# A change to a kernel

A Trainium2 kernel in Tile for eight cores. Each change is traced through the code before it is run; then its result is given, and at the end why.

## The inputs

From the reference program:

~~~python
kernel_name = 'mk_macaron_d1_jaxref_r4_fe6fb5'
~~~

The reference program's inputs, by name, type and shape, before any split over the cores:

~~~text
L0_attn_u: bfloat16 [2, 1024, 512]
L0_attn_W_in: bfloat16 [2320, 512]
L0_attn_conv_w: bfloat16 [1280, 1, 4]
L0_attn_conv_b: bfloat16 [1280]
L0_attn_dt_bias: bfloat16 [16]
L0_attn_A_log: bfloat16 [16]
L0_attn_D: bfloat16 [16]
L0_attn_norm_w: bfloat16 [1024]
L0_attn_W_out: bfloat16 [512, 1024]
L0_ffn_W_router: bfloat16 [512, 8]
L0_ffn_We_gate: bfloat16 [8, 512, 352]
L0_ffn_We_up: bfloat16 [8, 512, 352]
L0_ffn_We_down: bfloat16 [8, 352, 512]
L0_ffn_Ws_gate: bfloat16 [512, 704]
L0_ffn_Ws_up: bfloat16 [512, 704]
L0_ffn_Ws_down: bfloat16 [704, 512]
~~~

## The kernel

This version passes the check below. Parts that the changes do not touch are left out, as marked.

~~~python
import contextlib
import numpy as np
import ml_dtypes
import concourse.bass as bass
import concourse.tile as tile
from concourse import mybir
# ... lines 7 to 12 stand in the diff
NE, DE, DS, D = 8, 352, 704, 512
HALO = 4
CAP = 96
EC = 3
T1 = 256 + HALO
GROUPS = [list(range(8))]
def input_shard_spec():
    return {}
def kernel(tc, ins, outs):
    nc = tc.nc
    out = outs[0]
    u = ins["L0_attn_u"][:, :, :].rearrange("b s d -> (b s) d")
# ... lines 25 to 38 stand in the diff
        q = r % 4
        msk[r * P:(r + 1) * P, 0] = 0.0 if q == 0 else 1.0
        for k in range(3):
            msk[r * P:(r + 1) * P, 1 + k] = 1.0 if k < q else 0.0
        msk[r * P:(r + 1) * P, 4] = i < 64
        msk[r * P:(r + 1) * P, 5] = i >= 64
    msk_d = nc.inline_tensor(msk, name="msk")
    pid = nc.partition_id()
    with tc.sbuf_pool(name="w", bufs=1) as W, \
            tc.sbuf_pool(name="a", bufs=1) as A, \
            tc.psum_pool(name="ps", bufs=4) as PS:
        def wk(shape, dt=F32):
            return PS.tile(shape, dt, tag="wk", name="wk")
        def acc(shape, dt=F32):
            return PS.tile(shape, dt, tag="acc", name="acc")
        def warm(n):
            pw_ = wk([P, P])
            for _ in range(n):
                tc.keep_in_program_order(nc.tensor.matmul(pw_[:], lhsT=ident, rhs=ident, start=True, stop=True))
        stage = contextlib.ExitStack()
        L2 = stage.enter_context(tc.sbuf_pool(name="l2", bufs=1))
        f1s = contextlib.ExitStack()
        F1 = f1s.enter_context(tc.sbuf_pool(name="f1", bufs=1))
        H1 = f1s.enter_context(tc.sbuf_pool(name="h1", bufs=3))
        x_h = F1.tile([HALO, D], BF, name="x_h")
        x_m = F1.tile([P, 2, D], BF, name="x_m")
# ... lines 65 to 76 stand in the diff
        su = W.tile([P, 4, DS], BF, name="su")
        sd = W.tile([P, 6, D], BF, name="sd")
        eg = W.tile([P, 4, NE * DE + 32], BF, name="eg")
        eu = W.tile([P, 4, NE * DE + 32], BF, name="eu")
        ed = W.tile([P, NE * EC, D], BF, name="ed")
        nc.vector.memset(eg[:, :, NE * DE:], 0.0)
        nc.vector.memset(eu[:, :, NE * DE:], 0.0)
        wsg = ins["L0_ffn_Ws_gate"][:, :].rearrange("(k p) h -> p k h", p=P)
        wsu = ins["L0_ffn_Ws_up"][:, :].rearrange("(k p) h -> p k h", p=P)
        for a0, a1 in ((0, 256), (256, DS)):
            nc.sync.dma_start(out=sg[:, :, a0:a1], in_=wsg[:, :, a0:a1])
            nc.sync.dma_start(out=su[:, :, a0:a1], in_=wsu[:, :, a0:a1])
# ... lines 89 to 93 left out
        winT = W.tile([P, 4, 2320], BF, name="winT")
        woT = W.tile([P, 8, D], BF, name="woT")
        mk = W.tile([P, 6], F32, name="mk")
        cw = W.tile([P, 10, 4], BF, name="cw")
        cbias = W.tile([P, 10], BF, name="cbias")
        nw = W.tile([P, 8], BF, name="nw")
        hp = W.tile([1, 48], BF, name="hp")
        for e in range(NE):
            nc.sync.dma_start(out=eg[:, :, e * DE:(e + 1) * DE], in_=weg[e].rearrange("(k p) h -> p k h", p=P))
            nc.sync.dma_start(out=eu[:, :, e * DE:(e + 1) * DE], in_=weu[e].rearrange("(k p) h -> p k h", p=P))
            nc.sync.dma_start(out=ed[:, e * EC:e * EC + 2, :], in_=wed[e, 0:256, :].rearrange("(m p) d -> p m d", p=P))
            nc.sync.dma_start(out=ed[0:96, e * EC + 2, :], in_=wed[e, 256:352, :])
            if e == 1:
                nc.sync.dma_start(out=mk[:], in_=msk_d[bass.ds(pid * P, P), :])
# ... lines 108 to 110 left out
                for j, nm in enumerate(("L0_attn_dt_bias", "L0_attn_A_log", "L0_attn_D")):
                    nc.sync.dma_start(out=hp[:, j * 16:(j + 1) * 16], in_=ins[nm][:].rearrange("(o k) -> o k", o=1))
        for r0, r1 in ((1024, 2320), (0, 1024)):
            nc.sync.dma_start_transpose(out=winT[:, :, r0:r1], in_=W_in[r0:r1, :])
        nc.sync.dma_start_transpose(out=woT[:], in_=W_out[:, :])
        nhalf = W.tile([P, 4], F32, name="nhalf")
        nc.vector.memset(nhalf[:], -0.5)
        phase = {"load": None, "acts": []}
        def nosync(later, earlier):
            tc.add_manual_dep(later.ins, earlier.ins.name,
                              mybir.DependencyInfo(mybir.DependencyClass.NoSync, mybir.DependencyReason.DATA), reason="table set")
        def tset(name):
            ld = nc.scalar.preload_act_table_set(name)
            for a_ in phase["acts"]:
                nosync(ld, a_)
            phase["load"], phase["acts"] = ld, []
        def act(*args, **kw):
            a_ = nc.scalar.activation(*args, **kw)
            nosync(a_, phase["load"])
            phase["acts"].append(a_)
            return a_
        SILU, EXPS = "silu_and_others", "natural_log_exp_and_others"
# ... lines 133 to 145 stand in the diff
            two = F.tile([P, n, 8], F32, name="two_" + tag)
            nc.vector.memset(two[:], -3.0e38)
            for j in range(n):
                nc.vector.max(top[:, j, :], lg[:, j, :])
            ex = F.tile([P, n, NE], F32, name="ex_" + tag)
            nc.vector.tensor_tensor(ex[:], lg[:], top[:, :, 0:1].to_broadcast([P, n, NE]), OP.subtract)
            th = F.tile([P, n, NE], F32, name="th_" + tag)
            act(th[:], ex[:], AF.Tanh, scale=0.5)
            yield
            nc.vector.tensor_copy(two[:, :, 0:2], top[:, :, 0:2])
            for j in range(n):
# ... lines 157 to 163 stand in the diff
            nc.vector.scalar_tensor_tensor(ex[:], th[:], 1.0, ex[:], OP.add, OP.mult)
            sm = F.tile([P, n], F32, name="sm_" + tag)
            nc.vector.tensor_reduce(sm[:], ex[:], AX.X, OP.add)
            yield
            nc.vector.reciprocal(sm[:], sm[:])
            nc.vector.tensor_tensor(sel[:], sel[:], ex[:], OP.mult)
            if len(cmb) == 1:
                nc.vector.tensor_tensor(cmb[0][:], sel[:], sm[:, :].unsqueeze(2).to_broadcast([P, n, NE]), OP.mult)
            else:
                nc.vector.tensor_tensor(sel[:], sel[:], sm[:, :].unsqueeze(2).to_broadcast([P, n, NE]), OP.mult)
# ... lines 174 to 179 stand in the diff
            chunks.append((sg, su, m * P, w_, sd[:w_, m, :], []))
        for m in range(NE * EC):
            e, j = divmod(m, EC)
            w_ = min(P, DE - j * P)
            chunks.append((eg, eu, e * DE + j * P, w_, ed[:w_, m, :], [(0, w_, e)]))
        NCH = len(chunks)
        def ffn(H, xT, T, cbr, seq, down, hdt, late_ok=False):
            pend = []
            for item in seq:
                if callable(item):
                    item()
                    continue
                ci, (a0, a1) = item
                g_, u_, c0, w_, dw, segs = chunks[ci]
                n = a1 - a0
                pg, pu = wk([P, n]), wk([P, n])
                for k in range(4):
                    nc.tensor.matmul(pg[:w_, :], lhsT=g_[:, k, c0:c0 + w_], rhs=xT[:, k, a0:a1], start=k == 0, stop=k == 3)
                for k in range(4):
                    nc.tensor.matmul(pu[:w_, :], lhsT=u_[:, k, c0:c0 + w_], rhs=xT[:, k, a0:a1], start=k == 0, stop=k == 3)
                if late_ok and a0 == P:
                    h_ = H.tile([P, P], BF, tag=f"hl{ci}", bufs=1, name="s_")
                else:
                    h_ = H.tile([P, T], hdt if segs else BF, tag="s" if segs else "h2", name="s_")
                act(h_[:w_, :n], pg[:w_, :], AF.Silu)
                nc.vector.tensor_tensor(h_[:w_, :n], h_[:w_, :n], pu[:w_, :], OP.mult)
                if segs:
                    h2 = H.tile([P, T], BF, tag="h2", name="h2")
                    for p0, p1, e in reversed(segs):
                        nc.vector.tensor_tensor(h2[0:p1, :n], h_[0:p1, :n], cbr[0:p1, e, a0:a1], OP.mult)
                    h_ = h2
                pend.append((ci, h_, w_, dw, a0, a1))
                if len(pend) > 1:
# ... lines 213 to 231 stand in the diff
        nc.vector.memset(mv[:], 1.0)
        for j, (ap, r) in enumerate(rows1):
            st = F1.tile([P, 6], F32, name=f"st{j}")
            nc.vector.bn_stats(st[:r], ap)
            nc.vector.bn_aggr(mv[:r, j, :], st[:r])
        rs = F1.tile([P, 3], F32, name="rs")
        nc.vector.tensor_scalar_add(rs[:], mv[:, :, 1], 1e-5)
        rsqrt_pow(rs[:], rs[:], 3)
        xrT = F1.tile([P, 4, T1], BF, name="xrT")
        xT = F1.tile([P, 4, T1], BF, name="xT")
        def tp(dst, rows, tiles, T, eng):
            for hf in range(2):
                pt = wk([P, 2, T], BF)
                for kk in range(2):
                    k = hf * 2 + kk
                    for ap, (c0, n) in zip(rows, tiles):
                        nc.tensor.transpose(pt[:, kk, c0:c0 + n], ap[:n, k * P:(k + 1) * P], ident[:n, :n])
                if eng[hf] == "v":
                    nc.vector.tensor_copy(dst[:, 2 * hf:2 * hf + 2, :], pt[:])
                else:
                    nc.scalar.copy(dst[:, 2 * hf:2 * hf + 2, :], pt[:])
        nA = HALO + P
        poA = [acc([P, 2, nA]) for _ in range(2)]
        poB = acc([P, 4, P])
        zrow = F1.tile([1, 512], BF, name="zrow")
        nc.vector.memset(zrow[:], 0.0)
        for p_ in (poA[0][:], poA[1][:], poB[:]):
            n_ = p_.shape[1] * p_.shape[2]
            nc.tensor.matmul(p_.rearrange("p a b -> p (a b)"), lhsT=ones[0:1, :], rhs=zrow[:, :n_], start=True, stop=False)
        warm(12)
        tp(xrT, [ap for ap, _ in rows1], t1, T1, "aa")
        warm(8)
        xns = []
        for j, (ap, r) in enumerate(rows1):
            xn = F1.tile([P, D], BF, name=f"xn{j}")
            nc.vector.tensor_scalar(xn[:r], ap, mv[:r, j, 0:1], rs[:r, j:j + 1], OP.subtract, OP.mult)
            xns.append(xn)
        tp(xT, xns, t1, T1, "va")
        pl = wk([P, 4, NE])
        for j, (c0, r) in enumerate(t1):
            for k in range(4):
                nc.tensor.matmul(pl[:r, j, :], lhsT=xrT[:, k, c0:c0 + r], rhs=wr[:, k, :], start=k == 0, stop=k == 3)
# ... lines 274 to 280 stand in the diff
            cs = F1.tile([P, NE], F32, name="cs")
            nc.vector.tensor_copy(cs[:], pl[:, 3, :])
            nm = F1.tile([P, 3], F32, name="nm")
            nc.vector.tensor_scalar_mul(nm[:], mv[:, :, 0], -1.0)
            for j, (c0, r) in enumerate(t1):
# ... lines 286 to 292 stand in the diff
        cbf = W.tile([P, 10], F32, name="cbf")
        nwf = W.tile([P, 8], F32, name="nwf")
        identf = W.tile([P, P], F32, name="identf")
        dg = W.tile([P, 10, 4, P], BF, name="dg")
        dD = W.tile([P, 8, P], BF, name="dD")
        def to_cols(dst, src):
            v = src.rearrange("p k (j two) -> p k j two", two=2)
            nc.vector.tensor_scalar_mul(dst, v[:, :, :, 0], mk[:, 4:5])
            nc.vector.scalar_tensor_tensor(dst, v[:, :, :, 1], mk[:, 5:6], dst, OP.mult, OP.add)
        def setup():
            php = wk([P, 48])
            nc.tensor.matmul(php[:], lhsT=ones[0:1, :], rhs=hp[:], start=True, stop=True)
            nc.vector.tensor_copy(hpb[:], php[:])
            to_cols(Dcol[:], hpb[:, 32:48].unsqueeze(1))
            nc.gpsimd.tensor_copy(cwf[:], cw[:])
            nc.gpsimd.tensor_copy(cbf[:], cbias[:])
            nc.gpsimd.tensor_copy(nwf[:], nw[:])
            nc.gpsimd.tensor_copy(identf[:], ident)
            for k in (8, 0, 1, 2, 3, 4, 5, 6, 7, 9):
                for t in range(4):
                    nc.gpsimd.tensor_scalar_mul(dg[:, k, t, :], ident, cwf[:, k, t:t + 1])
            for j in range(8):
                nc.gpsimd.tensor_scalar_mul(dD[:, j, :], ident, Dcol[:, 0, j:j + 1])
# ... lines 316 to 333 stand in the diff
                    nc.tensor.matmul(poA[k // 2][:, k % 2, 0:HALO], lhsT=x_h[:, kx], rhs=ident2[:HALO, :HALO], start=False, stop=False)
                    nc.tensor.matmul(poB[:, k, :], lhsT=x_m[:, 1, kx], rhs=ident2, start=False, stop=False)
# ... lines 336 to 344 stand in the diff
        x1T, x1lo = x1HL[:, 0], x1HL[:, 1]
        def ln2_part(b):
            c0, n = (0, nA) if b == 0 else (nA, P)
            src = [poA[0][:], poA[1][:]] if b == 0 else [poB[:, 0:2, :], poB[:, 2:4, :]]
            cl = slice(c0, c0 + n)
            nc.vector.tensor_scalar_mul(x1T[:, 0:2, cl], src[0], 0.5)
            nc.scalar.mul(x1T[:, 2:4, cl], src[1], 0.5)
            pm = wk([P, n])
            for k in range(4):
                nc.tensor.matmul(pm[:], lhsT=onesd, rhs=x1T[:, k, cl], start=k == 0, stop=k == 3)
            yield
            for hf in range(2):
                ks = slice(2 * hf, 2 * hf + 2)
                nc.vector.tensor_tensor(xcs[:, 0, ks, cl], x1T[:, ks, cl], pm[:].unsqueeze(1).to_broadcast([P, 2, n]), OP.subtract)
                nc.scalar.square(xcs[:, 1, ks, cl], xcs[:, 0, ks, cl])
            yield
            pv = wk([P, 2])
            grp = [(0, HALO + b * P, P)] + ([(1, 0, HALO)] if b == 0 else [])
# ... lines 363 to 365 left out
            rv = L2.tile([P, 2], F32, name=f"rv{b}")
            if b == 0:
                nc.vector.memset(rv[:], 1.0)
            for j, t0, r in grp:
                nc.vector.tensor_scalar_add(rv[:r, j:j + 1], pv[:r, j:j + 1], 1e-5)
            ng = len(grp)
            pw = rsqrt_pow(rv[:, :ng], rv[:, :ng], ng)
            if b == 0:
                nc.vector.tensor_scalar_mul(rv[:, 1:2], rv[:, 1:2], mk[:, 0:1])
            yield
            pr = wk([P, n])
            for j, t0, r in grp:
                nc.tensor.matmul(pr[:, t0 - c0:t0 - c0 + r], lhsT=rv[:r, j:j + 1].to_broadcast([r, P]), rhs=identf[:r, :r],
                                 start=True, stop=True)
            xo = nc.vector.tensor_tensor(xn2T[:, :, cl], xcs[:, 0, :, cl], pr[:].unsqueeze(1).to_broadcast([P, 4, n]), OP.mult)
            yield pw, xo
            for hf in range(2):
                ks = slice(2 * hf, 2 * hf + 2)
# ... lines 384 to 394 stand in the diff
        tset(EXPS)
        Aneg = MB.tile([P, 16], F32, name="Aneg")
        act(Aneg[:], hpb[:, 16:32], AF.Exp)
        dts = MB.tile([P, 2, 16], F32, name="dts")
        a_bf = MB.tile([P, 2, 16], BF, name="a_bf")
        al = [MB.tile([P, 16, P], BF, name=f"al{c}", tag=f"al{c}") for c in range(2)]
        def dt_part(c):
            pdt = wk([P, 16])
            for k in range(4):
                nc.tensor.matmul(pdt[:], lhsT=xn2T[:, k, HALO + c * P:HALO + (c + 1) * P], rhs=winT[:, k, 2304:2320],
                                 start=k == 0, stop=k == 3)
            dtr = MB.tile([P, 16], F32, name=f"dtr{c}")
            nc.vector.tensor_tensor(dtr[:], pdt[:], hpb[:, 0:16], OP.add)
# ... lines 408 to 411 left out
            nc.vector.scalar_tensor_tensor(dts[:, c, :], dtr[:], 0.0, ab[:], OP.max, OP.add)
            nc.vector.scalar_tensor_tensor(a_bf[:, c, :], dts[:, c, :], -1.0, Aneg[:], OP.mult, OP.mult)
        def al_part(c):
            for hs, eng in ((slice(0, 8), nc.gpsimd), (slice(8, 16), nc.vector)):
                eng.tensor_tensor(al[c][:, hs], sgt.unsqueeze(1).to_broadcast([P, 8, P]),
                                  a_bf[:, c, hs].unsqueeze(2).to_broadcast([P, 8, P]), OP.mult)
        xbc = MB.tile([P, 10, T1], BF, name="xbc", tag="xbc")
        def in_part(b):
            cl = slice(0, nA) if b == 0 else slice(nA, T1)
            n = cl.stop - cl.start
            for gi, (k0, k1) in enumerate(((8, 10), (0, 3), (3, 6), (6, 8))):
                px = wk([P, k1 - k0, n])
# ... lines 424 to 429 left out
                else:
                    nc.scalar.copy(xbc[:, k0:k1, cl], px[:])
# ... lines 432 to 473 left out
        inc0 = cc.remote_dma_broadcast_einops(evt[:], tot[:], remote_sem=cc.sems[0], repeat="R p f -> S p R f")
# ... lines 475 to 478 left out
        for _ in range(3):
# ... lines 480 to 499 left out
        def conv(k, dst):
            pb = wk([P, 256])
# ... lines 502 to 536 left out
        for g in range(2):
            gs = slice(512 * g, 512 * (g + 1))
            for j in range(4 * g, 4 * g + 4):
                conv(j, xsT[:, j, :])
            pt = acc([P, 2, 4, P], BF)
# ... lines 542 to 546 left out
        pt = wk([P, 2, P], BF)
# ... lines 548 to 550 left out
        for g in range(2):
# ... lines 552 to 560 left out
            incs.append(cc.remote_dma_broadcast_einops(every[g][:].rearrange("p r j n -> p r (j n)"),
                                                       pay[g][:].rearrange("p j n -> p (j n)"),
                                                       remote_sem=cc.sems[1 + g], repeat="R p f -> S p R f"))
        def xd(c):
            for g in range(2):
                gs = slice(512 * g, 512 * (g + 1))
# ... lines 567 to 577 left out
        G = MB.tile([P, 2, P], BF, name="G")
# ... lines 579 to 603 left out
        yo = MB.tile([P, 8, P], BF, name="yo", tag="X0")
# ... lines 605 to 611 left out
        for c in range(2):
            cs_ = slice(c * P, (c + 1) * P)
            for g in range(2):
                gs = slice(4 * g, 4 * g + 4)
                py = acc([P, 4, P])
# ... lines 617 to 630 left out
        for c in range(2):
            pt = wk([P, 4, P])
# ... lines 633 to 649 left out
        x2 = L2.tile([P, 2, D], F32, name="x2", tag="x1z")
        def mix(c):
            cs_ = slice(c * P, (c + 1) * P)
            for g in range(2):
                gs = slice(4 * g, 4 * g + 4)
# ... lines 655 to 661 left out
        def proj(c):
# ... lines 663 to 668 left out
            nc.vector.tensor_scalar(rr[:, c:c + 1], pss[:], 1.0 / 1024, 1e-5, OP.mult, OP.add)
            rsqrt_pow(rr[:, c:c + 1], rr[:, c:c + 1], 1)
            nc.vector.scalar_tensor_tensor(x2[:, c, :], px[:], rr[:, c:c + 1], x1[:, c, :], OP.mult, OP.add)
# ... lines 672 to 679 left out
        F2 = stage.enter_context(tc.sbuf_pool(name="f2", bufs=1, reuse_waits="tile"))
        H2 = stage.enter_context(tc.sbuf_pool(name="h2", bufs=3, reuse_waits="tile"))
        t2 = [(0, P), (P, P)]
        xl3 = F2.tile([P, 4, 256], BF, name="xl3")
        x3 = L2.tile([P, 2, 1024], BF, name="x3", tag="x1HL")
        xT3 = x3[:, 0].rearrange("p (k t) -> p k t", k=4)
        xn3 = [x3[:, 1, c * D:(c + 1) * D] for c in range(2)]
        xf3 = [F2.tile([P, D], F32, name=f"xf3{c}") for c in range(2)]
        xlo = [F2.tile([P, D], BF, name=f"xlo{c}") for c in range(2)]
        def ln3_a(c):
            nc.vector.bn_stats(st3[:, c, :], x2[:, c, :])
# ... lines 691 to 693 left out
        def t3(dst, row, c, eng):
            pt = wk([P, 4, P], BF)
            for k in range(4):
                nc.tensor.transpose(pt[:, k, :], row[:, k * P:(k + 1) * P], ident)
            if eng == "v":
                nc.vector.tensor_copy(dst[:, :, c * P:(c + 1) * P], pt[:])
            else:
                nc.scalar.copy(dst[:, :, c * P:(c + 1) * P], pt[:])
        def ln3_b(c):
            nc.vector.tensor_scalar(xn3[c], x2[:, c, :], mv3[:, c, 0:1], rs3[:, c:c + 1], OP.subtract, OP.mult)
            t3(xT3, xn3[c], c, "a")
        def ln3_c(c):
# ... lines 706 to 717 stand in the diff
            yield
            ln3_c(1)
            t3(xl3, xlo[1], 1, "a")
            yield
            pl = wk([P, 2, NE])
            for j, (c0, r) in enumerate(t2):
                for hl, xx in enumerate((xT3, xl3)):
                    for k in range(4):
                        nc.tensor.matmul(pl[:, j, :], lhsT=xx[:, k, c0:c0 + P], rhs=wr[:, k, :],
# ... lines 727 to 802 stand in the diff
        def down_half(v, ci, hc, w_, dw):
            nc.tensor.matmul(pf1[v][:], lhsT=hc, rhs=dw[:, v * 256:(v + 1) * 256], start=ci == 0, stop=ci == 5)
        def down2(ci, h_, w_, dw, a0, a1):
            if a0 == 0:
                nc.tensor.matmul(pf0[:], lhsT=h_[:w_, 0:P], rhs=dw, start=ci == 0, stop=False)
            if a1 == 256:
                args = (ci, h_[:w_, P - a0:256 - a0], w_, dw)
                down_half(0, *args)
                if ci >= LATE:
                    late.append(args)
# ... lines 813 to 818 left out
        fin0 = F2.tile([P, D], BF, name="fin0")
        fin1 = [F2.tile([P, 256], BF, name=f"fin1{v}") for v in range(2)]
        all0 = F2.tile([P, 8, D], BF, name="all0")
        all1 = [F2.tile([P, 8, 256], BF, name=f"all1{v}") for v in range(2)]
        ov = out[:, :, :].rearrange("b s d -> (b s) d").rearrange("(r c p) d -> c p r d", c=2, p=P)
        LATE = 3
        seq2 = [(0, (0, P)), lambda: ln3_b(1), (1, (0, P)), step(r2), (0, (P, 256)), (2, (0, P)), step(r2),
                (1, (P, 256)), step(r2), (3, (0, P)), step(r2), (2, (P, 256)), step(r2), (4, (0, P)), step(r2), (5, (0, P)), step(r2)]
        with tc.collective(replica_groups=GROUPS, shared_outs=[all0[:], all1[0][:], all1[1][:]], sems=3) as cc:
# ... lines 828 to 848 stand in the diff
                    down_half(1, *args)
                nc.vector.scalar_tensor_tensor(fin1[v][:], pf1[v][:], 0.5, x2[:, 1, v * 256:(v + 1) * 256], OP.mult, OP.add)
            parts = [(fin0, all0, ov[0])] + [(fin1[v], all1[v], ov[1][:, :, v * 256:(v + 1) * 256]) for v in range(2)]
            for arm in tc.SwitchCoreId([mybir.EngineType.Pool, mybir.EngineType.SP], n=256):
                rank = arm.logical % 8
                if rank == 0:
                    cc.wait_entry_barrier(synchronizes=[all0[:]])
                    for fin, _, o_ in parts:
                        nc.sync.dma_start(out=o_[:, 0, :], in_=fin[:])
                    for n_, (_, al_, o_) in enumerate(parts):
                        cc.wait_inc(cc.sems[n_], 4 * 8 + 3 * 16, acquire=[al_[:]])
                        nc.sync.dma_start(out=o_[:, 1:8, :], in_=al_[:, 1:8, :])
                else:
                    peer = get_cc_xor_peer_info(arm.logical, rank, node_id_4=arm.node_id_4)
                    for n_, (fin, al_, _) in enumerate(parts):
                        cc.remote_dma(al_[:, rank, :], fin[:], remote_sem=cc.sems[n_], pid=peer.peer_pid,
                                      routing_id=peer.peer_routing_id, dma_engine_mask=peer.peer_dma_mask)
        stage.close()
~~~

## The check

Each version is built for the chip and then run in the instruction-level simulator with its race detector on. The run must end, and the outputs must be finite and agree with the reference within bounds. A version can fail by a data race, a semaphore race, a deadlock, NaN or inf, wrong values, a read of memory that it has not written, or a refusal by the build. The simulator fills memory that was never written with NaN and refuses most reads of bytes that still belong to an earlier tile. Tile gives a tile its slot at its first write; tiles of one tag take their slots in the order in which the code first writes them, while other ready work may be reordered; a deadlock over slots is found when the kernel is built.

## Change 1, to the kernel above

~~~diff
--- before.py
+++ after.py
@@ -7,6 +7,7 @@
 from concourse.replica_groups import get_cc_xor_peer_info
 F32 = mybir.dt.float32
 BF = mybir.dt.bfloat16
+I32 = mybir.dt.int32
 AF = mybir.ActivationFunctionType
 OP = mybir.AluOpType
 AX = mybir.AxisListType
@@ -25,14 +26,16 @@
     W_in, W_out = ins["L0_attn_W_in"], ins["L0_attn_W_out"]
     P = 128
     i = np.arange(P)
-    cst = np.zeros((P, 8 * P), np.float32)
+    cst = np.zeros((P, 8 * P + NE * HALO), np.float32)
     cst[:, 0:128] = np.eye(P)
     cst[:, 256:384] = (i[:, None] <= i[None, :])
     cst[:, 384:512] = 1.0
     cst[:, 512:640] = (i[:, None] > i[None, :])
     cst[:, 640:768] = 1.0 / D
     cst[:, 768:896] = 2.0 * np.eye(P)
-    cst[:, 896:1024] = i[None, :] + 1.0
+    cst[:, 896:992] = i[None, :CAP] + 1.0
+    cst[:, 992:996] = 1000.0
+    cst[CAP:CAP + HALO, 1024:] = np.tile(np.eye(HALO), (1, NE))
     cst_d = nc.inline_tensor(cst.astype(ml_dtypes.bfloat16), name="cst")
     msk = np.zeros((8 * P, 6), np.float32)
     for r in range(8):
@@ -65,12 +68,13 @@
         for c in range(2):
             nc.sync.dma_start(out=x_m[:, c, :], in_=u[bass.ds(pid * 256 + c * P, P), :])
         nc.sync.dma_start(out=x_h[:], in_=u[bass.ds((pid * 256 + 2048 - HALO) % 2048, HALO), :])
-        cb_t = W.tile([P, 8 * P], BF, name="cb_t")
+        cb_t = W.tile([P, 8 * P + NE * HALO], BF, name="cb_t")
         nc.scalar.dma_start(out=cb_t[:], in_=cst_d[:, :])
         ident, ident0 = cb_t[:, 0:128], cb_t[:, 0:256]
         tri, ones, trio = cb_t[:, 256:384], cb_t[:, 384:512], cb_t[:, 256:512]
         sgt, onesd, ident2 = cb_t[:, 512:640], cb_t[:, 640:768], cb_t[:, 768:896]
-        slots = cb_t[:, 896:896 + CAP]
+        slots = cb_t[:, 896:896 + CAP + HALO]
+        hslot = cb_t[0:CAP + HALO, 1024:1024 + NE * HALO]
         wr = W.tile([P, 4, NE], BF, name="wr")
         nc.scalar.dma_start(out=wr[:], in_=ins["L0_ffn_W_router"][:, :].rearrange("(k p) e -> p k e", p=P))
         sg = W.tile([P, 4, DS], BF, name="sg")
@@ -133,13 +137,6 @@
         tset(SILU)
         def rsqrt_pow(dst, src, n):
             return nc.gpsimd.tensor_tensor(dst, src, nhalf[:src.shape[0], :n], OP.pow)
-        def cbr_expert(cbr, cmbs, e, tiles, T):
-            pb = wk([P, T])
-            for j, (c0, r) in enumerate(tiles):
-                for n_, cmb in enumerate(cmbs):
-                    nc.tensor.matmul(pb[:, c0:c0 + r], lhsT=cmb[:r, j, e:e + 1].to_broadcast([r, P]), rhs=ident[:r, :r],
-                                     start=n_ == 0, stop=n_ == len(cmbs) - 1)
-            nc.scalar.copy(cbr[:, e, :], pb[:])
         def route(F, lg, n, tag, cmb, mask=None):
             top = F.tile([P, n, 8], F32, name="top_" + tag)
             sel = F.tile([P, n, NE], F32, name="sel_" + tag)
@@ -157,7 +154,7 @@
                 nc.vector.match_replace(sel[:, j, :], two[:, j, :], lg[:, j, :], -3.0e38)
             nc.vector.tensor_tensor(sel[:], sel[:], lg[:], OP.not_equal)
             if mask is not None:
-                nc.vector.tensor_copy(mask[:], sel[:])
+                nc.vector.tensor_copy(mask[:], sel[:, 0:2, :])
             yield
             nc.vector.tensor_scalar(ex[:], th[:], -1.0, 1.0, OP.mult, OP.add)
             nc.vector.reciprocal(ex[:], ex[:])
@@ -174,6 +171,131 @@
                 nc.vector.tensor_copy(cmb[0][:], sel[:])
                 nc.vector.tensor_tensor(cmb[1][:], sel[:], cmb[0][:], OP.subtract)
             yield
+        hselw = W.tile([HALO, CAP + HALO], BF, name="hselw")
+        nc.vector.memset(hselw[:], 0.0)
+        nc.vector.tensor_copy(hselw[:, CAP:], ident[:HALO, :HALO])
+        hsel = hselw[:]
+        class Moe:
+            def __init__(self, F, H, halo, xn, xT, cmb, sdt, tag):
+                self.F, self.H, self.halo, self.xn, self.xT, self.cmb, self.sdt = F, H, halo, xn, xT, cmb, sdt
+                self.w = w = CAP + halo
+                self.msk = F.tile([P, 2, NE], BF, name="msk" + tag)
+                self.q = F.tile([P, 2, NE], BF, name="q" + tag)
+                self.G = [F.tile([P, NE, w], BF, name=f"G{c}" + tag) for c in range(2)]
+                self.S = F.tile([w, NE, halo + 256], BF, name="S" + tag)
+                self.gate = F.tile([w, NE], F32, name="gate" + tag)
+                self.xg = F.tile([P, 4, NE, w], BF, name="xg" + tag)
+                self.m1 = F.tile([1, 1], F32, name="m1" + tag)
+                self.flag = F.tile([1, 1], I32, name="flag" + tag)
+                if halo:
+                    for k in range(4):
+                        nc.vector.tensor_copy(self.xg[:, k, :, CAP:], xT[:, k, 0:halo].unsqueeze(1).to_broadcast([P, NE, halo]))
+                    nc.vector.tensor_copy(self.S[:, :, 0:halo], hslot.rearrange("p (e t) -> p e t", e=NE))
+            def place(self):
+                msk, w = self.msk, self.w
+                pq = wk([P, 3, NE])
+                nc.tensor.matmul(pq[:, 0, :], lhsT=tri, rhs=msk[:, 0, :], start=True, stop=True)
+                nc.tensor.matmul(pq[:, 1, :], lhsT=ones, rhs=msk[:, 0, :], start=True, stop=False)
+                nc.tensor.matmul(pq[:, 1, :], lhsT=tri, rhs=msk[:, 1, :], start=False, stop=True)
+                for c in range(2):
+                    nc.tensor.matmul(pq[:, 2, :], lhsT=ones, rhs=msk[:, c, :], start=c == 0, stop=c == 1)
+                nc.vector.tensor_tensor(self.q[:], pq[:, 0:2, :], msk[:], OP.mult)
+                for c in range(2):
+                    nc.vector.tensor_tensor(self.G[c][:], slots[:, :w].unsqueeze(1).to_broadcast([P, NE, w]),
+                                            self.q[:, c, :].unsqueeze(2).to_broadcast([P, NE, w]), OP.is_equal)
+                nc.vector.tensor_reduce(self.m1[:], pq[0:1, 2, :], AX.X, OP.max)
+                nc.vector.tensor_scalar(self.flag[:], self.m1[:], float(CAP), None, OP.is_gt)
+            def gather(self, hf):
+                es = slice(4 * hf, 4 * hf + 4)
+                for k in range(4):
+                    px_ = wk([P, 4, self.w])
+                    for c in range(2):
+                        nc.tensor.matmul(px_[:].rearrange("p e s -> p (e s)"), lhsT=self.xn[c][:, k * P:(k + 1) * P],
+                                         rhs=self.G[c][:, es, :].rearrange("p e s -> p (e s)"), start=c == 0, stop=c == 1)
+                    if k % 2:
+                        nc.vector.tensor_copy(self.xg[:, k, es, 0:CAP], px_[:, :, 0:CAP])
+                    else:
+                        nc.scalar.copy(self.xg[:, k, es, 0:CAP], px_[:, :, 0:CAP])
+            def gates(self):
+                pg_ = wk([self.w, NE])
+                n = 2 * len(self.cmb)
+                for e in range(NE):
+                    srcs = [(self.G[c][:, e, :], cmb[:, c, e:e + 1]) for cmb in self.cmb for c in range(2)]
+                    if self.halo:
+                        srcs += [(hsel, cmb[:HALO, 2, e:e + 1]) for cmb in self.cmb]
+                    for i_, (l_, r_) in enumerate(srcs):
+                        nc.tensor.matmul(pg_[:, e:e + 1], lhsT=l_, rhs=r_, start=i_ == 0, stop=i_ == len(srcs) - 1)
+                nc.vector.tensor_copy(self.gate[:], pg_[:])
+            def sT(self, hf):
+                pt = wk([self.w, 4, 2, P], BF)
+                for e in range(4):
+                    for c in range(2):
+                        nc.tensor.transpose(pt[:, e, c, :], self.G[c][:, 4 * hf + e, :], ident)
+                nc.scalar.copy(self.S[:, 4 * hf:4 * hf + 4, self.halo:], pt[:].rearrange("p e c t -> p e (c t)"))
+            def ups(self, e, exact):
+                pg, pu = wk([P, EC, self.w]), wk([P, EC, self.w])
+                for po, w in ((pg, eg), (pu, eu)):
+                    for j in range(EC):
+                        c0, m = e * DE + j * P, min(P, DE - j * P) if exact else P
+                        for k in range(4):
+                            nc.tensor.matmul(po[:m, j, :], lhsT=w[:, k, c0:c0 + m], rhs=self.xg[:, k, e, :], start=k == 0, stop=k == 3)
+                s_ = self.H.tile([P, EC, self.w], self.sdt, tag="es", name="es")
+                h_ = self.H.tile([P, EC, self.w], BF, tag="eh", name="eh")
+                for m, js in ((P, slice(0, 2)), (DE - 2 * P, slice(2, 3))) if exact else ((P, slice(0, EC)),):
+                    act(s_[:m, js], pg[:m, js], AF.Silu)
+                    nc.vector.tensor_tensor(h_[:m, js], s_[:m, js], pu[:m, js], OP.mult)
+                return h_
+            def downs(self, e, h_):
+                py = wk([self.w, D])
+                for j in range(EC):
+                    w_ = min(P, DE - j * P)
+                    self.pin = nc.tensor.matmul(py[:], lhsT=h_[:w_, j, :], rhs=ed[:w_, e * EC + j, :], start=j == 0, stop=j == EC - 1)
+                y_ = self.H.tile([self.w, D], BF, tag="ey", name="ey")
+                nc.scalar.mul(y_[:], py[:], self.gate[:, e:e + 1])
+                return y_
+            def overflow(self, add):
+                F, H = self.F, self.H
+                rv = nc.values_load(self.flag[:], min_val=0, max_val=1)
+                with tc.If(rv != 0):
+                    go = F.tile([P, 2, NE], F32, name="go")
+                    gs = F.tile([P, 2, NE], F32, name="gs")
+                    nc.vector.tensor_copy(gs[:], self.cmb[0][:, 0:2, :])
+                    for cmb in self.cmb[1:]:
+                        nc.vector.tensor_tensor(gs[:], gs[:], cmb[:, 0:2, :], OP.add)
+                    nc.vector.tensor_scalar(go[:], self.q[:], float(CAP), None, OP.is_gt)
+                    nc.vector.tensor_tensor(go[:], go[:], gs[:], OP.mult)
+                    with tc.For_i(0, NE, 1) as e:
+                        ho = []
+                        for j in range(EC):
+                            w_ = min(P, DE - j * P)
+                            pg, pu = wk([P, 256]), wk([P, 256])
+                            for po, w in ((pg, eg), (pu, eu)):
+                                for k in range(4):
+                                    nc.tensor.matmul(po[:w_, :], lhsT=w[:, k, bass.ds(e * DE + j * P, w_)], rhs=self.xT[:, k, self.halo:],
+                                                     start=k == 0, stop=k == 3)
+                            s_ = H.tile([P, 256], self.sdt, tag="os", bufs=1, name="os")
+                            h_ = H.tile([P, 256], BF, tag=f"oh{j}", bufs=1, name="oh")
+                            nc.scalar.activation(s_[:w_, :], pg[:w_, :], AF.Silu)
+                            nc.vector.tensor_tensor(h_[:w_, :], s_[:w_, :], pu[:w_, :], OP.mult)
+                            ho.append((h_, w_))
+                        for c in range(2):
+                            py = wk([P, D])
+                            for j, (h_, w_) in enumerate(ho):
+                                nc.tensor.matmul(py[:], lhsT=h_[:w_, c * P:(c + 1) * P],
+                                                 rhs=ed[:w_, bass.ds(e * EC + j, 1), :].rearrange("p o d -> p (o d)"), start=j == 0, stop=j == EC - 1)
+                            add(c, py, go[:, c, bass.ds(e, 1)])
+            def run(self, scat, exact):
+                hs, ys = {}, {}
+                for e in range(NE):
+                    hs[e] = self.ups(e, exact)
+                    if e >= 1:
+                        ys[e - 1] = self.downs(e - 1, hs.pop(e - 1))
+                    if e >= 2:
+                        scat(e - 2, ys.pop(e - 2))
+                def prev():
+                    ys[e] = self.downs(e, hs.pop(e))
+                    scat(e - 1, ys.pop(e - 1))
+                return prev, lambda: scat(e, ys.pop(e))
         chunks = []
         for m in range(6):
             w_ = min(P, DS - m * P)
@@ -213,19 +335,6 @@
                     down(*pend.pop(0))
             while pend:
                 down(*pend.pop(0))
-        def with_cbr(seq, cbr_of):
-            first = {6 + e * EC: [e] for e in range(NE)}
-            done, res = set(), []
-            for it in seq:
-                if not callable(it):
-                    ahead = min(it[0] + (it[0] >= 6), NCH - 1)
-                    for ci in range(6, ahead + 1):
-                        if ci in first and ci not in done:
-                            done.add(ci)
-                            for e in first[ci]:
-                                res.append(lambda e=e: cbr_of(e))
-                res.append(it)
-            return res
         t1 = [(HALO, P), (HALO + P, P), (0, HALO)]
         rows1 = [(x_m[:, 0, :], P), (x_m[:, 1, :], P), (x_h[:], HALO)]
         mv = F1.tile([P, 3, 2], F32, name="mv")
@@ -274,7 +383,7 @@
         for k in range(4):
             nc.tensor.matmul(pl[:, 3, :], lhsT=ones, rhs=wr[:, k, :], start=k == 0, stop=k == 3)
         cmb1 = [F1.tile([P, 3, NE], BF, name=f"cmb1{i_}") for i_ in range(2)]
-        cbr1 = F1.tile([P, NE, T1], F32, name="cbr1")
+        moe1 = Moe(F1, H1, HALO, xns, xT, cmb1, F32, "1")
         def router1():
             lg = F1.tile([P, 3, NE], F32, name="lg1")
             nc.vector.memset(lg[:], 0.0)
@@ -286,7 +395,23 @@
                 nc.vector.scalar_tensor_tensor(lg[:r, j, :], cs[:r], nm[:r, j:j + 1], pl[:r, j, :], OP.mult, OP.add)
             yield
             nc.vector.tensor_tensor(lg[:], lg[:], rs[:, :].unsqueeze(2).to_broadcast([P, 3, NE]), OP.mult)
-            yield from route(F1, lg, 3, "1", cmb1)
+            rt = route(F1, lg, 3, "1", cmb1, moe1.msk)
+            next(rt)
+            yield
+            next(rt)
+            moe1.place()
+            yield
+            for _ in rt:
+                pass
+            yield
+            moe1.gather(0)
+            yield
+            moe1.gates()
+            moe1.sT(0)
+            yield
+            moe1.gather(1)
+            moe1.sT(1)
+            yield
         hpb = W.tile([P, 48], F32, name="hpb")
         Dcol = W.tile([P, 1, 8], F32, name="Dcol")
         cwf = W.tile([P, 10, 4], F32, name="cwf")
@@ -316,18 +441,13 @@
         st3 = A.tile([P, 2, 6], F32, name="st3")
         mv3 = A.tile([P, 2, 2], F32, name="mv3")
         rs3 = A.tile([P, 2], F32, name="rs3")
-        SPL = NCH - 7
-        seqs = [(ci, (0, T1)) for ci in range(SPL)] + [(ci, (0, nA)) for ci in range(SPL, NCH)] + \
-            [(ci, (nA, T1)) for ci in range(SPL, NCH)]
         def down1(ci, h_, w_, dw, a0, a1):
             for k in range(4):
                 lw_ = dw[:, k * P:(k + 1) * P]
                 if a0 == 0:
-                    nc.tensor.matmul(poA[k // 2][:, k % 2, :], lhsT=lw_, rhs=h_[:w_, 0:nA], start=False,
-                                     stop=ci == NCH - 1 and k % 2 == 1)
+                    nc.tensor.matmul(poA[k // 2][:, k % 2, :], lhsT=lw_, rhs=h_[:w_, 0:nA], start=False, stop=False)
                 if a1 == T1:
-                    nc.tensor.matmul(poB[:, k, :], lhsT=lw_, rhs=h_[:w_, nA - a0:T1 - a0], start=False,
-                                     stop=ci == NCH - 1 and k == 3)
+                    nc.tensor.matmul(poB[:, k, :], lhsT=lw_, rhs=h_[:w_, nA - a0:T1 - a0], start=False, stop=ci == 5 and k == 3)
                 if ci == 0:
                     kx = slice(k * P, (k + 1) * P)
                     nc.tensor.matmul(poA[k // 2][:, k % 2, HALO:], lhsT=x_m[:, 0, kx], rhs=ident2, start=False, stop=False)
@@ -336,9 +456,20 @@
         r1 = router1()
         def step(g):
             return lambda: next(g, None)
-        seq1 = with_cbr(seqs, lambda e: cbr_expert(cbr1, cmb1, e, t1, T1))
-        for n_, at in enumerate((1, 3, 5, 7, 9)):
-            seq1.insert(at, step(r1))
+        def scat1(e, y_):
+            for k in range(4):
+                m_ = nc.tensor.matmul(poA[k // 2][:, k % 2, :], lhsT=y_[:, k * P:(k + 1) * P], rhs=moe1.S[:, e, 0:nA], start=False,
+                                      stop=e == NE - 1 and k % 2 == 1)
+                if k == 0:
+                    nosync(m_, moe1.pin)
+            for k in range(4):
+                nc.tensor.matmul(poB[:, k, :], lhsT=y_[:, k * P:(k + 1) * P], rhs=moe1.S[:, e, nA:T1], start=False, stop=False)
+        def over1(c, py, go):
+            yo = H1.tile([P, D], F32, tag="yo", bufs=1, name="yo")
+            nc.vector.tensor_scalar_mul(yo[:], py[:], go)
+            for k in range(4):
+                dst = poA[k // 2][:, k % 2, HALO:] if c == 0 else poB[:, k, :]
+                nc.tensor.matmul(dst, lhsT=yo[:, k * P:(k + 1) * P], rhs=identf[:], start=False, stop=False)
         x1HL = L2.tile([P, 2, 4, T1], BF, name="x1HL", tag="x1HL")
         xcs = L2.tile([P, 2, 4, T1], BF, name="xcs", tag="xcs")
         xn2T = L2.tile([P, 4, T1], BF, name="xn2T")
@@ -384,11 +515,18 @@
                 s_ = src[hf][:, :, HALO:] if b == 0 else src[hf]
                 m_ = slice(HALO + b * P, HALO + (b + 1) * P)
                 nc.vector.scalar_tensor_tensor(x1lo[:, ks, m_], s_, 0.5, x1T[:, ks, m_], OP.mult, OP.subtract)
-        seq1.insert(12, setup)
+        LATE1 = 3
+        seq1 = []
+        for ci in range(6):
+            seq1 += [(ci, (0, T1 if ci < LATE1 else nA)), step(r1)]
         gA, gB = ln2_part(0), ln2_part(1)
-        for at in (5, 4, 3, 1):
-            seq1.insert(len(seq1) - at, step(gA))
-        ffn(H1, xT, T1, cbr1, seq1, down1, F32)
+        ffn(H1, xT, T1, None, seq1 + [setup], down1, F32)
+        for _ in r1:
+            pass
+        moe1.overflow(over1)
+        prev, last1 = moe1.run(scat1, True)
+        tail = [(ci, (nA, T1)) for ci in range(LATE1, 6)]
+        ffn(H1, xT, T1, None, [prev, tail[0], last1, step(gA), tail[1], step(gA), tail[2], step(gA)], down1, F32)
         f1s.close()
         mbs = contextlib.ExitStack()
         MB = mbs.enter_context(tc.sbuf_pool(name="mb", bufs=1, reuse_waits="tile"))
@@ -706,12 +844,7 @@
             nc.vector.tensor_scalar(xf3[c][:], x2[:, c, :], mv3[:, c, 0:1], rs3[:, c:c + 1], OP.subtract, OP.mult)
             nc.vector.tensor_tensor(xlo[c][:], xf3[c][:], xn3[c], OP.subtract)
         cmb2 = [F2.tile([P, 2, NE], BF, name="cmb2")]
-        msk2 = F2.tile([P, 2, NE], BF, name="msk2")
-        q2 = F2.tile([P, 2, NE], BF, name="q2")
-        G2 = [F2.tile([P, NE, CAP], BF, name=f"G2{c}") for c in range(2)]
-        ST2 = F2.tile([CAP, NE, 2, P], BF, name="ST2")
-        gate2 = F2.tile([CAP, NE], F32, name="gate2")
-        xg2 = F2.tile([P, 4, NE, CAP], BF, name="xg2")
+        moe2 = Moe(F2, H2, 0, xn3, xT3, cmb2, BF, "2")
         def router2():
             ln3_c(0)
             t3(xl3, xlo[0], 0, "a")
@@ -727,76 +860,30 @@
                                          start=hl == 0 and k == 0, stop=hl == 1 and k == 3)
             lg = F2.tile([P, 2, NE], F32, name="lg2")
             nc.vector.tensor_copy(lg[:], pl[:])
-            rt = route(F2, lg, 2, "2", cmb2, msk2)
+            rt = route(F2, lg, 2, "2", cmb2, moe2.msk)
             next(rt)
             yield
             next(rt)
-            pq = wk([P, 2, NE])
-            nc.tensor.matmul(pq[:, 0, :], lhsT=tri, rhs=msk2[:, 0, :], start=True, stop=True)
-            nc.tensor.matmul(pq[:, 1, :], lhsT=ones, rhs=msk2[:, 0, :], start=True, stop=False)
-            nc.tensor.matmul(pq[:, 1, :], lhsT=tri, rhs=msk2[:, 1, :], start=False, stop=True)
-            nc.vector.tensor_tensor(q2[:], pq[:], msk2[:], OP.mult)
-            for c in range(2):
-                nc.vector.tensor_tensor(G2[c][:], slots.unsqueeze(1).to_broadcast([P, NE, CAP]),
-                                        q2[:, c, :].unsqueeze(2).to_broadcast([P, NE, CAP]), OP.is_equal)
-            yield
-            gather(0)
+            moe2.place()
+            yield
+            moe2.gather(0)
             yield
             for _ in rt:
                 pass
             yield
-            gates()
-            for hf in range(2):
-                sT(hf)
-            gather(1)
-            yield
-        def gather(hf):
-            es = slice(4 * hf, 4 * hf + 4)
-            for k in range(4):
-                px_ = wk([P, 4, CAP])
-                for c in range(2):
-                    nc.tensor.matmul(px_[:].rearrange("p e s -> p (e s)"), lhsT=xn3[c][:, k * P:(k + 1) * P],
-                                     rhs=G2[c][:, es, :].rearrange("p e s -> p (e s)"), start=c == 0, stop=c == 1)
-                if k % 2:
-                    nc.vector.tensor_copy(xg2[:, k, es, :], px_[:])
-                else:
-                    nc.scalar.copy(xg2[:, k, es, :], px_[:])
-        def gates():
-            pg_ = wk([CAP, NE])
-            for e in range(NE):
-                for c in range(2):
-                    nc.tensor.matmul(pg_[:, e:e + 1], lhsT=G2[c][:, e, :], rhs=cmb2[0][:, c, e:e + 1], start=c == 0, stop=c == 1)
-            nc.vector.tensor_copy(gate2[:], pg_[:])
-        def sT(hf):
-            pt = wk([CAP, 4, 2, P], BF)
-            for e in range(4):
-                for c in range(2):
-                    nc.tensor.transpose(pt[:, e, c, :], G2[c][:, 4 * hf + e, :], ident)
-            nc.scalar.copy(ST2[:, 4 * hf:4 * hf + 4], pt[:])
-        def ups2(e):
-            pg, pu = wk([P, EC, CAP]), wk([P, EC, CAP])
-            for po, w in ((pg, eg), (pu, eu)):
-                for j in range(EC):
-                    c0 = e * DE + j * P
-                    for k in range(4):
-                        nc.tensor.matmul(po[:, j, :], lhsT=w[:, k, c0:c0 + P], rhs=xg2[:, k, e, :], start=k == 0, stop=k == 3)
-            s_ = H2.tile([P, EC, CAP], BF, tag="es", name="es")
-            act(s_[:], pg[:], AF.Silu)
-            h_ = H2.tile([P, EC, CAP], BF, tag="eh", name="eh")
-            nc.vector.tensor_tensor(h_[:], s_[:], pu[:], OP.mult)
-            return h_
-        def downs2(e, h_):
-            py = wk([CAP, D])
-            for j in range(EC):
-                w_ = min(P, DE - j * P)
-                nc.tensor.matmul(py[:], lhsT=h_[:w_, j, :], rhs=ed[:w_, e * EC + j, :], start=j == 0, stop=j == EC - 1)
-            y_ = H2.tile([CAP, D], BF, tag="ey", name="ey")
-            nc.scalar.mul(y_[:], py[:], gate2[:, e:e + 1])
-            return y_
+            moe2.gates()
+            moe2.sT(0)
+            moe2.sT(1)
+            moe2.gather(1)
+            yield
         def scat2(e, y_):
-            nc.tensor.matmul(pf0[:], lhsT=ST2[:, e, 0, :], rhs=y_[:], start=False, stop=e == NE - 1)
+            nosync(nc.tensor.matmul(pf0[:], lhsT=moe2.S[:, e, 0:P], rhs=y_[:], start=False, stop=e == NE - 1), moe2.pin)
             for v in range(2):
-                nc.tensor.matmul(pf1[v][:], lhsT=ST2[:, e, 1, :], rhs=y_[:, v * 256:(v + 1) * 256], start=False, stop=False)
+                nc.tensor.matmul(pf1[v][:], lhsT=moe2.S[:, e, P:256], rhs=y_[:, v * 256:(v + 1) * 256], start=False, stop=False)
+        goh = F2.tile([P, 1], F32, name="goh")
+        def over2(c, py, go):
+            nc.vector.tensor_scalar_mul(goh[:], go, 0.5)
+            nc.vector.scalar_tensor_tensor(x2[:, c, :], py[:], goh[:], x2[:, c, :], OP.mult, OP.add)
         pf0 = acc([P, 512])
         pf1 = [acc([P, 256]) for _ in range(2)]
         late = []
@@ -828,21 +915,12 @@
             ffn(H2, xT3, 256, None, seq2, down2, BF, late_ok=True)
             for _ in r2:
                 pass
-            hs, ys = {}, {}
-            for e in range(NE):
-                hs[e] = ups2(e)
-                if e >= 1:
-                    ys[e - 1] = downs2(e - 1, hs.pop(e - 1))
-                if e >= 2:
-                    scat2(e - 2, ys.pop(e - 2))
-            e = NE - 1
+            moe2.overflow(over2)
+            prev, last2 = moe2.run(scat2, False)
             tail1 = [(ci, (P, 256)) for ci in range(LATE, 6)]
             def last():
-                scat2(e, ys.pop(e))
+                last2()
                 nc.vector.scalar_tensor_tensor(fin0[:], pf0[:], 0.5, x2[:, 0, :], OP.mult, OP.add)
-            def prev():
-                ys[e] = downs2(e, hs.pop(e))
-                scat2(e - 1, ys.pop(e - 1))
             ffn(H2, xT3, 256, None, [tail1[0], prev, tail1[1], last, tail1[2]], down2, BF, late_ok=True)
             for v in range(2):
                 for args in late if v else ():
~~~

### Trace

1. The diff in order:
   - `I32` is added. `cst`/`cb_t` grow to 1056 columns, `slots` to 100 columns, and `hslot` is new.
   - `cbr_expert` and `with_cbr` go. The mask copy narrows to `sel[:, 0:2, :]`.
   - `hselw` and class `Moe` are new: tiles msk, q, G, S, gate, xg, m1, flag; tags es, eh, ey, os, oh0-2; a runtime `If` with a `For_i`.
   - `router1` gains place, gather, gates and sT. `down1` changes its stop flags. `scat1` and `over1` write poA and poB.
   - `seq1`, the tail and the `gA` steps are rebuilt. FFN 2 moves to `moe2`, with `over2` writing x2.

2. Constants. `cst[:, 896:992]` is 96 columns holding 1..96, and 992:996 hold 1000, which is 250·4 and exact in bf16. `cst[CAP:CAP + HALO, 1024:]` is 4 by 32, and `np.tile(np.eye(4), (1, 8))` is 4 by 32. The DMA of `cst_d` into the equally wide `cb_t` writes every byte. `slots` spans 896:996 and stays clear of `hslot` at 1024.

3. Does G match a halo slot by accident? `q` is at most 256, exact in bf16, and never 1000. So G columns 96..99 are zero, and S rows 96..99 are zero for main tokens. S columns 0:4 come from `hslot`: rows 0..95 zero, row 96+t one at column t for every expert. `sT` writes `self.S[:, .., self.halo:]`, 256 columns, from pt `[100, 4, 2, 128]`. Together they fill all 260 columns.

4. Is every byte of xg written before `ups`? Columns 96:100 come from `xT[:, k, 0:halo]`, which `tp` filled from the tile `(0, HALO)` before `moe1` is built. Columns 0:96 come from `gather(0)` for experts 0..3 and `gather(1)` for 4..7. Both `gather` calls read only `xns[0]` and `xns[1]`, which are full 128-row tiles; the four-row `xn2` is not used.

5. The generator order. Advances of r1: 1 writes lg; 2 scales it and runs route to its Tanh; 3 makes the mask and calls `place`; 4 finishes cmb; 5 is `gather(0)`; 6 is `gates` and `sT(0)`. Six `step(r1)` calls stand in seq1, and `for _ in r1` then runs `gather(1)` and `sT(1)`. `overflow` and `run` come after that, so all tiles have writers.

6. PSUM shapes against 2048 B:
   - pg and pu: 3·100·4 = 1200.
   - gather: 4·100·4 = 1600, with 400 output columns.
   - sT: 4·2·128·2 = 2048 exactly.
   - py: 512·4 = 2048.
   - pq: 96.

   Each is one bank. In `gates`, expert e's `start` clears the bank's bits while the earlier columns' groups are complete. The Trainium skill's PSUM page says only bits are cleared, not data, so these columns survive. The halo term, `hsel` `[4, 100]` against `cmb[:4, 2, e]`, puts the halo gate in rows 96..99.

7. The open groups. poA and poB were opened by the zero matmul in separate banks. Everything added later, `over1` included, uses `start=False`, so no second start clears them. In `over1` yo and identf are both F32, and identf is written in `setup`, traced at the end of the first ffn. Each term adds to the same sum that is later halved. The last poA write is `scat1(7)` with stop at k = 1 and 3; poB's last is chunk 5, k = 3.

8. `run` by hand. e=0: ups 0. e=1: ups 1, downs 0. e=2: ups 2, downs 1, scat 0. e=7: ups 7, downs 6, scat 5. `prev`: downs 7, scat 6. `last`: scat 7. The captured `e` is 7. At most two ey tiles live of three, and two eh of three. `nosync(m_, moe1.pin)` points from a later matmul to an earlier one, so no cycle arises. One ups takes two wk slots of four, and downs one more. Their readers depend on no later tile, so the slots turn over.

9. Unwritten rows at j = 2? With `exact` the matmul writes 96 rows, and act and multiply cover `[:128, 0:2]` and `[:96, 2:3]`. `downs` reads 96 rows of h_ and ed. Without it, 128 columns are read; for e=7 that ends at 2848, inside the memset padding. Both are covered.

10. The tail of FFN 1. Chunks 3..5 ran on (0, 132) first and run on (132, 260) now. `rhs=h_[:w_, nA - a0:T1 - a0]` is 0:128, matching n = 128. Chunks 0..2 cover both halves, and x is added at chunk 0 to both. The first `step(gA)` reads poA after `last1`, so the sum is complete; poB is a different bank.

11. Is gA advanced far enough? Previously four steps were taken, ending at `yield pw, xo`, after xn2T was written. Now three are taken, ending after `pw`. The xn2T write for part 0 falls to the omitted lines. A drain before `dt_part(0)` and `in_part(0)` would close it; a single `next` would not. The deciding lines are left out, so this stays open.

12. Overflow. The flag is the maximum of `pq[0:1, 2, :]` against 96, computed on VectorE into I32; row 0 holds totals because lhsT is `ones`. Tokens with q > 96 have no G column, so nothing is counted twice. Per trip there are eight wk tiles, each consumed in turn. `ed` is read for 96 rows at j = 2. `over2` adds 0.5·go·y to x2, which fin0 and fin1 then read; xn3 was taken earlier. Silu inside uses a plain activation, while the SILU set is the one loaded.

13. Engine rules. `place` gives VectorE one PSUM input per instruction, GpSimd receives no PSUM operand, and the ey scaling is on ScalarE. Per-partition pointer `go[:, c, bass.ds(e, 1)]` has a register offset; the Trainium skill does not say it is refused.

14. Space. F1 loses 8320 B (cbr1) and gains 3200 + 4160 + 6400 plus small tiles. H1 loses tag s, 3120, and gains about 13080. The net is some 15.6 KB. The large W tiles sum to about 129 KB, and F1, H1 and L2 to under 60 KB, below 208 KiB with room.

15. Weighing. No printed line gives a certain fault. The riskiest new access is the scatter through S and the halo columns of xg, closed by the `hslot` and `xT` copies in the constructor. What remains is the missing fourth gA step, which would be a read of unwritten xn2T, and the runtime branch inside the second collective. The forecast is a pass.

Verdict before the run: it passes the check (chance of passing: 66 in 100).

### Result

The version read memory that it had not written, or went out of bounds.

~~~text
concourse.bass_interp.WorkerFailure: Worker process crashed during simulation: 1 (exit code 1), 2 (exit code 1), 3 (exit code 1), 4 (exit code 1), 5 (exit code 1), 6 (exit code 1), 7 (exit code 1), 8 (exit code 1)
Worker 1 raised RuntimeError: Attempt to read data for sbuf tensor xn2T_327 (id: 60) accessed memory that's uninitialized
(The other workers' errors are in this exception's `raised`, and on stderr.)
~~~

## Trying a fix

Step 11 found it: the message names `xn2T_327`, the tile whose part 0 `ln2_part(0)` writes before its fourth yield. The printed tail takes three `step(gA)`; the replaced inserts took four. The repair appends the missing one, which restores the state that the left-out lines likely expect.

~~~diff
--- before.py
+++ after.py
@@ -527,5 +527,5 @@
         prev, last1 = moe1.run(scat1, True)
         tail = [(ci, (nA, T1)) for ci in range(LATE1, 6)]
-        ffn(H1, xT, T1, None, [prev, tail[0], last1, step(gA), tail[1], step(gA), tail[2], step(gA)], down1, F32)
+        ffn(H1, xT, T1, None, [prev, tail[0], last1, step(gA), tail[1], step(gA), tail[2], step(gA), step(gA)], down1, F32)
         f1s.close()
         mbs = contextlib.ExitStack()
~~~

The fourth advance traces `pr` and the write of `xn2T[:, :, 0:132]` before any later reader, and leaves the generator at `yield pw, xo` as before. It adds one `wk` tile, whose reader follows at once. All inputs, `identf` included, are written earlier. The remaining risk is what the early stop hid: the collectives and the second use of `Moe` with its runtime branch. That risk weighs less than the exact match of the state. Chance of passing: 84 in 100.

The patched version passed the check.

The run confirms that the fourth `step(gA)` cures the fault and that nothing it hid fails the check; the patched version was not run on a chip. The patch adds no wait of its own and gives up no part of the change. That the left-out lines expect four advances was a guess, which the pass supports. A `next(gA)` between the tail's `ffn` call and `f1s.close()` would trace the same write.

## Why change 1 failed

A tile must be written, in traced order, before it is read: a dependency tracker has no earlier write to wait for. The rule comes from the code and the message. Before the change, `for at in (5, 4, 3, 1)` supplied the advance that reached the write. A chip (not run) would be harmed: it would read whatever bytes SBUF held, so the projections from the normalised input would be wrong.

The trace in hindsight. Step 11 found the place and counted correctly. Its remark that a single `next` before `dt_part(0)` and `in_part(0)` would not close the gap is false: after three advances, one more executes the write for part 0, and one more is all that the patched version adds. It then left the matter open because of omitted lines, and step 15 turned that into "No printed line gives a certain fault".

What went untested was the interface. The diff does not touch the later consumers of `gA`, and they had been passing with a generator advanced exactly four times. Nothing added in the diff supplies the lost advance. A drain or one more `next` in the omitted code, before the first reader, could have hidden it, so certainty was not available, but the mismatch outweighed that guess and the 66 given to a pass.

Step 15 also ranked the scatter through `moe1.S` as the riskiest access, above a counted mismatch. The sums of steps 6, 8 and 14 hold when recounted: 1200, 1600 and 2048 B, and about 15.4 KB net plus small tiles.

To carry over. When a change rebuilds a sequence that advances a generator, count the advances before and after against its yields, and note which write falls beyond the last one. If later consumers are unchanged, treat a lower count as a likely read before the write, unless an added line, or an unchanged line ahead of the first reader, makes it up.
